# Hand-synchronised MoE, LoRA and masked-mixture kernel: per-DMA semaphores for the first token half and the start-up hand-offs around it

A Trainium2 kernel in raw Bass, reviewed for correctness before it was run.

## The reference

~~~python
import numpy as np
import jax
import jax.numpy as jnp
def _softmax(x, axis=-1):
    return jax.nn.softmax(x, axis=axis)
def _gelu(x):
    return jax.nn.gelu(x, approximate=True)
def _silu(x):
    return jax.nn.silu(x)
def _sigmoid(x):
    return jax.nn.sigmoid(x)
def _layernorm(x, axis=-1, eps=1e-05):
    m = jnp.mean(x, axis=axis, keepdims=True)
    v = jnp.var(x, axis=axis, keepdims=True)
    return (x - m) / jnp.sqrt(v + eps)
def _scatter_add(tgt, idx, src, axis=0):
    return tgt.at[idx].add(src)
def _segment_sum(src, seg, n):
    return jax.ops.segment_sum(src, seg, n)
kernel_name = 'mk_cond_resid_d4_seqx_r4_97d714'
def setup_inputs(seed: int=0):
    np.random.seed(seed)
    _w = jnp.asarray
    def _rec_inputs():
        import jax
        import jax.numpy as jnp
        _rk = jax.random.key(seed)
        x = 7.22e-05 + 1 * jax.random.normal(jax.random.fold_in(_rk, 1), (2, 1024, 256), jnp.float32)
        _lenS = 1024 - jax.random.randint(jax.random.fold_in(_rk, 7), (2,), 0, max(1, 1024 // 4) + 1, jnp.int32)
        _lenS2 = 1024 - jax.random.randint(jax.random.fold_in(_rk, 8), (2,), 0, max(1, 1024 // 4) + 1, jnp.int32)
        cond_8 = -0.104238 + 1.01173 * jax.random.normal(jax.random.fold_in(_rk, 11), (2, 8), jnp.float32)
        return (x, cond_8)
    x, cond_8 = _rec_inputs()
    def _L0_cond_setup():
        import jax, jax.numpy as jnp
        import numpy as np
        TOP_K = 2
        NUM_MOE_LAYERS = 12
        def _gemma_mlp(x, gate_w, up_w, down_w):
            g = jnp.einsum('bsh,hi->bsi', x, gate_w)
            u = jnp.einsum('bsh,hi->bsi', x, up_w)
            return jnp.einsum('bsi,ih->bsh', jax.nn.gelu(g, approximate=True) * u, down_w)
        key = jax.random.key(seed)
        ks = jax.random.split(key, 8)
        B, S, H, I, E = (32, 64, 256, 1024, 8)
        std = 0.02
        return {'x': jax.random.normal(ks[0], (B, S, H), jnp.float32), 'router_logits': jax.random.normal(ks[1], (B, E), jnp.float32), 'skill_gate': jax.random.normal(ks[2], (E, H, I), jnp.float32) * std, 'skill_up': jax.random.normal(ks[3], (E, H, I), jnp.float32) * std, 'skill_down': jax.random.normal(ks[4], (E, I, H), jnp.float32) * std, 'shared_gate': jax.random.normal(ks[5], (H, I), jnp.float32) * std, 'shared_up': jax.random.normal(ks[6], (H, I), jnp.float32) * std, 'shared_down': jax.random.normal(ks[7], (I, H), jnp.float32) * std}
    _L0_cond_all = _L0_cond_setup()
    _L0_cond_in = {k: v for k, v in _L0_cond_all.items() if k in ('skill_gate', 'skill_up', 'skill_down', 'shared_gate', 'shared_up', 'shared_down')}
    del _L0_cond_all
    def _L1_cond_setup():
        import jax, jax.numpy as jnp
        import numpy as np
        R = 16
        ALPHA = 32.0
        SCALING = ALPHA / R
        key = jax.random.key(seed)
        ks = jax.random.split(key, 6)
        B, T, C, O, E = (16, 375, 256, 256, 8)
        x = jax.random.normal(ks[0], (B, T, C), dtype=jnp.float32)
        w = jax.random.uniform(ks[1], (B, E), dtype=jnp.float32)
        W_base = jax.random.normal(ks[2], (O, C), dtype=jnp.float32) * 0.02
        b_base = jax.random.normal(ks[3], (O,), dtype=jnp.float32) * 0.02
        As = jax.random.normal(ks[4], (E, R, C), dtype=jnp.float32) * 0.02
        Bs = jax.random.normal(ks[5], (E, O, R), dtype=jnp.float32) * 0.02
        return {'x': x, 'w': w, 'W_base': W_base, 'b_base': b_base, 'As': As, 'Bs': Bs}
    _L1_cond_all = _L1_cond_setup()
    _L1_cond_in = {k: v for k, v in _L1_cond_all.items() if k in ('W_base', 'b_base', 'As', 'Bs')}
    del _L1_cond_all
    def _L2_cond_setup():
        import jax, jax.numpy as jnp
        import numpy as np
        key = jax.random.key(seed)
        k1, k2, k3, k4, k5 = jax.random.split(key, 5)
        B, N, T, O, G = (32, 64, 256, 256, 8)
        x = jax.random.normal(k1, (B, N, T), dtype=jnp.float32)
        y = jax.random.uniform(k2, (B, G), dtype=jnp.float32)
        weight = jax.random.normal(k3, (G, O, T), dtype=jnp.float32) * (1.0 / np.sqrt(T))
        mask = jax.random.uniform(k4, (O, T), dtype=jnp.float32)
        bias = jax.random.normal(k5, (O,), dtype=jnp.float32)
        return {'x': x, 'y': y, 'weight': weight, 'mask': mask, 'bias': bias}
    _L2_cond_all = _L2_cond_setup()
    _L2_cond_in = {k: v for k, v in _L2_cond_all.items() if k in ('weight', 'mask', 'bias')}
    del _L2_cond_all
    def _L3_cond_setup():
        import jax, jax.numpy as jnp
        import numpy as np
        key = jax.random.key(seed)
        k1, k2, k3, k4, k5 = jax.random.split(key, 5)
        B, N, T, O, G = (32, 64, 256, 256, 8)
        x = jax.random.normal(k1, (B, N, T), dtype=jnp.float32)
        y = jax.random.uniform(k2, (B, G), dtype=jnp.float32)
        weight = jax.random.normal(k3, (G, O, T), dtype=jnp.float32) * (1.0 / np.sqrt(T))
        mask = jax.random.uniform(k4, (O, T), dtype=jnp.float32)
        bias = jax.random.normal(k5, (O,), dtype=jnp.float32)
        return {'x': x, 'y': y, 'weight': weight, 'mask': mask, 'bias': bias}
    _L3_cond_all = _L3_cond_setup()
    _L3_cond_in = {k: v for k, v in _L3_cond_all.items() if k in ('weight', 'mask', 'bias')}
    del _L3_cond_all
    return {'x': x, 'cond_8': cond_8, 'L0_cond_skill_gate': _L0_cond_in['skill_gate'], 'L0_cond_skill_up': _L0_cond_in['skill_up'], 'L0_cond_skill_down': _L0_cond_in['skill_down'], 'L0_cond_shared_gate': _L0_cond_in['shared_gate'], 'L0_cond_shared_up': _L0_cond_in['shared_up'], 'L0_cond_shared_down': _L0_cond_in['shared_down'], 'L1_cond_W_base': _L1_cond_in['W_base'], 'L1_cond_b_base': _L1_cond_in['b_base'], 'L1_cond_As': _L1_cond_in['As'], 'L1_cond_Bs': _L1_cond_in['Bs'], 'L2_cond_weight': _L2_cond_in['weight'], 'L2_cond_mask': _L2_cond_in['mask'], 'L2_cond_bias': _L2_cond_in['bias'], 'L3_cond_weight': _L3_cond_in['weight'], 'L3_cond_mask': _L3_cond_in['mask'], 'L3_cond_bias': _L3_cond_in['bias']}
def reference(x, cond_8, L0_cond_skill_gate, L0_cond_skill_up, L0_cond_skill_down, L0_cond_shared_gate, L0_cond_shared_up, L0_cond_shared_down, L1_cond_W_base, L1_cond_b_base, L1_cond_As, L1_cond_Bs, L2_cond_weight, L2_cond_mask, L2_cond_bias, L3_cond_weight, L3_cond_mask, L3_cond_bias):
    import jax
    import jax.numpy as jnp
    def _L0_cond_ref(x, router_logits, skill_gate, skill_up, skill_down, shared_gate, shared_up, shared_down):
        import jax, jax.numpy as jnp
        import numpy as np
        TOP_K = 2
        NUM_MOE_LAYERS = 12
        def _gemma_mlp(x, gate_w, up_w, down_w):
            g = jnp.einsum('bsh,hi->bsi', x, gate_w)
            u = jnp.einsum('bsh,hi->bsi', x, up_w)
            return jnp.einsum('bsi,ih->bsh', jax.nn.gelu(g, approximate=True) * u, down_w)
        B = x.shape[0]
        E = skill_gate.shape[0]
        rw = jax.nn.softmax(router_logits.astype(jnp.float32), axis=-1)
        w, sel = jax.lax.top_k(rw, TOP_K)
        w = w / w.sum(axis=-1, keepdims=True)
        w = w.astype(x.dtype)
        scale = 1.0 / NUM_MOE_LAYERS
        w = scale * w + (1.0 - scale) * jax.lax.stop_gradient(w)
        dense_w = jnp.zeros((B, E), x.dtype).at[jnp.arange(B)[:, None], sel].add(w)
        def step(acc, params):
            g, u, d, we = params
            return (acc + we[:, None, None] * _gemma_mlp(x, g, u, d), None)
        out, _ = jax.lax.scan(step, jnp.zeros_like(x), (skill_gate, skill_up, skill_down, dense_w.T))
        out = out + _gemma_mlp(x, shared_gate, shared_up, shared_down)
        return out
    def _L1_cond_ref(x, w, W_base, b_base, As, Bs):
        import jax, jax.numpy as jnp
        import numpy as np
        R = 16
        ALPHA = 32.0
        SCALING = ALPHA / R
        out = jnp.einsum('btc,oc->bto', x, W_base) + b_base
        h = jnp.einsum('btc,erc->bter', x, As)
        lora = jnp.einsum('bter,eor,be->bto', h, Bs, w)
        return out + lora * SCALING
    def _L2_cond_ref(x, y, weight, mask, bias):
        import jax, jax.numpy as jnp
        import numpy as np
        masked_w = weight * mask[None, :, :]
        w_bot = jnp.einsum('bg,got->bot', y, masked_w)
        return jnp.einsum('bnt,bot->bno', x, w_bot) + bias
    def _L3_cond_ref(x, y, weight, mask, bias):
        import jax, jax.numpy as jnp
        import numpy as np
        masked_w = weight * mask[None, :, :]
        w_bot = jnp.einsum('bg,got->bot', y, masked_w)
        return jnp.einsum('bnt,bot->bno', x, w_bot) + bias
    x = x + _L0_cond_ref(x, cond_8, L0_cond_skill_gate, L0_cond_skill_up, L0_cond_skill_down, L0_cond_shared_gate, L0_cond_shared_up, L0_cond_shared_down)
    x = x + _L1_cond_ref(x, cond_8, L1_cond_W_base, L1_cond_b_base, L1_cond_As, L1_cond_Bs)
    x = x + _L2_cond_ref(x, cond_8, L2_cond_weight, L2_cond_mask, L2_cond_bias)
    x = x + _L3_cond_ref(x, cond_8, L3_cond_weight, L3_cond_mask, L3_cond_bias)
    return x
_drawn_inputs = setup_inputs
def setup_inputs(seed=0):
    import zlib
    import numpy as np
    out = dict(_drawn_inputs(seed))
    spreads = {}
    factors = {'L1_cond_b_base': 3.615}
    for name, (base, spread) in spreads.items():
        noise = np.random.default_rng([zlib.crc32(name.encode()), seed]).standard_normal(out[name].shape)
        drawn = base * np.exp(spread * noise) if base else spread * noise
        out[name] = jnp.asarray(drawn.astype(out[name].dtype))
    for name, factor in factors.items():
        out[name] = (out[name] * factor).astype(out[name].dtype)
    return out
~~~

## The kernel before

This version failed with a semaphore race:

~~~text
SemaphoreRace: Activation (I-629) waits for semaphore $106 x_first_in >= 16, which can be met by Activation (I-622) (incremented it to 16) and also by Activation (I-623) (incremented it to 32): on hardware the wait may pass after either.
~~~

~~~python
from contextlib import ExitStack
import concourse.bass as bass
import concourse.mybir as mybir
P = 128
F32 = mybir.dt.float32
F32R = mybir.dt.float32r
BF16 = mybir.dt.bfloat16
U32 = mybir.dt.uint32
ALU = mybir.AluOpType
ACT = mybir.ActivationFunctionType
AX = mybir.AxisListType
BATCHES = 2
TOKENS = 1024
HID = 256
INNER = 1024
EXPERTS = 8
GROUPS = 8
RANK = 16
TOP_K = 2
MOE_LAYERS = 12
OPERANDS = 8
LORA_SCALING = 32.0 / RANK
KT = HID // P
TN = 512
HALVES = TOKENS // TN
CPE = INNER // P
SHARED = EXPERTS
JOBS = 1 + TOP_K
CHUNKS = JOBS * CPE
PAIRS = CHUNKS // 2
PPE = CPE // 2
WARM_UP = 12
FOLD_PAIR = 8
GU = 2 * KT * P
def bass_moe_lora_masked_mixtures(nc, xT, cond, w_gate_up, w_down, w_base, lora_a, lora_b,
                                  mix2, mask2, mix3, mask3, biases, outT):
    with ExitStack() as ctx:
        def sb(name, shape, dt=F32):
            return ctx.enter_context(nc.sbuf_tensor(name, shape, dt))
        def bank(name):
            return ctx.enter_context(nc.psum_tensor(name, [P, TN], F32))
        def sem(name):
            return ctx.enter_context(nc.semaphore(name))
        def halves(name, shape):
            return sb(name + "_high", shape, F32R), sb(name + "_low", shape, F32R)
        def parts(name, shape):
            return sb(name, shape), *halves(name, shape)
        x = sb("x", [P, BATCHES, KT, TOKENS])
        x_high = sb("x_high", [P, BATCHES, KT, TOKENS], F32R)
        x_low = sb("x_low", [P, BATCHES, KT, TOKENS], F32R)
        gu_raw = sb("gu_raw", [P, 2, GU])
        gu_high = sb("gu_high", [P, 2, GU], F32R)
        gu_low = sb("gu_low", [P, 2, GU], F32R)
        dn_raw = sb("dn_raw", [P, 2, HID])
        dn_high = sb("dn_high", [P, 2, HID], F32R)
        dn_low = sb("dn_low", [P, 2, HID], F32R)
        gelu = sb("gelu", [P, HALVES, TN])
        hidden = sb("hidden", [P, HALVES, TN])
        h_high = sb("h_high", [P, 2, HALVES, TN], F32R)
        h_low = sb("h_low", [P, 2, HALVES, TN], F32R)
        zeros = sb("zeros", [P, P + TN], BF16)
        y = sb("y", [P, KT, TOKENS])
        logits = sb("logits", [P, BATCHES, EXPERTS])
        top = sb("top", [P, BATCHES, EXPERTS])
        pick = sb("pick", [P, BATCHES, EXPERTS], U32)
        pick_safe = sb("pick_safe", [P, BATCHES, EXPERTS], U32)
        neg_max = sb("neg_max", [P, BATCHES])
        prob = sb("prob", [P, BATCHES, EXPERTS])
        prob_sum = sb("prob_sum", [P, BATCHES])
        top_w = sb("top_w", [P, BATCHES, TOP_K])
        top_scaled = sb("top_scaled", [P, BATCHES, TOP_K])
        pair_weight = sb("pair_weight", [P, BATCHES * PAIRS])
        lora_w = sb("lora_w", [P, BATCHES])
        lora_w2 = sb("lora_w2", [P, BATCHES])
        la = sb("la", [P, HID])
        la_w, la_w_high, la_w_low = parts("la_w", [P, BATCHES, HID])
        lb, lb_high, lb_low = parts("lb", [P, HID])
        eye = sb("eye", [P, KT, HID])
        base = sb("base", [P, KT, HID])
        m2 = sb("m2", [P, KT, HID])
        m3 = sb("m3", [P, KT, HID])
        g2 = sb("g2", [P, GROUPS, KT * HID])
        g3 = sb("g3", [P, GROUPS, KT * HID])
        term = sb("term", [P, KT * HID])
        bias, bias_high, bias_low = parts("bias", [P, KT, 4])
        square = [P, BATCHES, KT, HID]
        a2, a2_high, a2_low = parts("a2", square)
        r3, r3_high, r3_low = parts("r3", square)
        product = sb("product", square)
        a1_high, a1_low = halves("a1", square)
        r23_high, r23_low = halves("r23", square)
        fold_high, fold_low = halves("fold", square)
        bias_out = sb("bias_out", [P, BATCHES, KT])
        gate = [bank(f"gate{i}") for i in range(HALVES)]
        up = [bank(f"up{i}") for i in range(HALVES)]
        acc = [[bank(f"acc{k}_{t}") for t in range(HALVES)] for k in range(KT)]
        cond_in = sem("cond_in")
        lora_w_in = sem("lora_w_in")
        x_in = [[sem(f"x_in{b}_{t}") for t in range(HALVES)] for b in range(BATCHES)]
        x_first_in = sem("x_first_in")
        gu_in = [sem(f"gu_in{i}") for i in range(2)]
        dn_in = [sem(f"dn_in{i}") for i in range(2)]
        mix2_in = sem("mix2_in")
        mix3_in = sem("mix3_in")
        small_in = sem("small_in")
        zeros_done = sem("zeros_done")
        weights_filled = sem("weights_filled")
        top_done = sem("top_done")
        pick_found = sem("pick_found")
        pick_done = sem("pick_done")
        neg_done = sem("neg_done")
        exp_done = sem("exp_done")
        route_step = sem("route_step")
        xh_first = sem("xh_first")
        xl_first = sem("xl_first")
        xh_done = sem("xh_done")
        xl_done = sem("xl_done")
        guh_done = sem("guh_done")
        gul_done = sem("gul_done")
        dnh_done = sem("dnh_done")
        dnl_done = sem("dnl_done")
        gate_done = sem("gate_done")
        up_done = sem("up_done")
        gelu_done = sem("gelu_done")
        h_done = sem("h_done")
        hh_done = sem("hh_done")
        hl_done = sem("hl_done")
        down_done = sem("down_done")
        pool_step = sem("pool_step")
        la_done = sem("la_done")
        base_done = sem("base_done")
        mixes_done = sem("mixes_done")
        fold_mm = sem("fold_mm")
        fold_out = sem("fold_out")
        operand_high = sem("operand_high")
        operand_low = sem("operand_low")
        x1_done = sem("x1_done")
        x1h_done = sem("x1h_done")
        x1l_done = sem("x1l_done")
        final_mm = sem("final_mm")
        final_out = sem("final_out")
        stored = sem("stored")
        block = ctx.enter_context(nc.Block())
        @block.sync
        def _(sp):
            def load(slot, expert, chunk, turn):
                if turn is not None:
                    sp.wait_ge(guh_done, 2 * turn - 1 + slot)
                    sp.wait_ge(gul_done, 2 * turn - 1 + slot)
                sp.dma_start(gu_raw[:, slot, :], w_gate_up[expert, chunk]).then_inc(gu_in[slot], 16)
                if turn is not None:
                    sp.wait_ge(dnh_done, 2 * turn - 1 + slot)
                    sp.wait_ge(dnl_done, 2 * turn - 1 + slot)
                sp.dma_start(dn_raw[:, slot, :], w_down[expert, chunk]).then_inc(dn_in[slot], 16)
            load(0, SHARED, 0, None)
            load(1, SHARED, 1, None)
            for t in range(HALVES):
                sp.dma_start(x[:, 1, :, t * TN:(t + 1) * TN], xT[1, t]).then_inc(x_in[1][t], 16)
            for dst, src in ((la, lora_a), (lb, lora_b), (base, w_base), (m2, mask2), (m3, mask3), (bias, biases)):
                sp.dma_start(dst[:], src).then_inc(small_in, 16)
            load(0, SHARED, 2, 1)
            load(1, SHARED, 3, 1)
            sp.dma_start(g2[:, :, :], mix2).then_inc(mix2_in, 16)
            with sp.Fori(2, PPE) as p:
                load(0, SHARED, 2 * p, p)
                load(1, SHARED, 2 * p + 1, p)
            sp.dma_start(g3[:, :, :], mix3).then_inc(mix3_in, 16)
            sp.wait_ge(pick_done, 1)
            for b in range(BATCHES):
                for j in range(b == 0, JOBS):
                    if j == 0:
                        expert = SHARED
                    else:
                        expert = sp.value_load(pick_safe[0:1, b, j - 1:j], min_val=0, max_val=EXPERTS - 1)
                    first = b * PAIRS + j * PPE
                    with sp.Fori(0, PPE) as p:
                        load(0, expert, 2 * p, p + first)
                        load(1, expert, 2 * p + 1, p + first)
            b = BATCHES - 1
            for n in range(KT * HALVES):
                t, k = n // KT, n % KT
                sp.wait_ge(final_out, 1 + n + KT * HALVES * b)
                sp.dma_start(outT[b, k, :, t * TN:(t + 1) * TN], y[:, k, t * TN:(t + 1) * TN]).then_inc(stored, 16)
            sp.wait_ge(stored, 16 * BATCHES * HALVES * KT)
        @block.gpsimd
        def _(pool):
            steps = 0
            def step(ins):
                nonlocal steps
                steps += 1
                ins.then_inc(pool_step, 1)
                pool.wait_ge(pool_step, steps)
            for b in range(BATCHES):
                pool.dma_start(lora_w[:, b:b + 1],
                               cond[b].unsqueeze(1).to_broadcast([EXPERTS, RANK])
                               ).then_inc(lora_w_in, 16)
            step(pool.memset(eye[:], 0.0))
            for k in range(KT):
                step(pool.affine_select(out=eye[:, k, :], in_=eye[:, k, :], compare_op=ALU.not_equal, fill=1.0,
                                        base=k * P, pattern=[[-1, HID]], channel_multiplier=1))
            pool.wait_ge(cond_in, 16)
            pool.wait_ge(lora_w_in, 16 * BATCHES)
            pool.wait_ge(small_in, 16 * 6)
            step(pool.tensor_scalar(lora_w2[:], lora_w[:], LORA_SCALING, 0.0, ALU.mult, ALU.add))
            for b in range(BATCHES):
                pool.tensor_scalar(la_w[:, b, :], la[:], lora_w2[:, b:b + 1], 0.0, ALU.mult, ALU.add
                                   ).then_inc(la_done, 1)
            pool.tensor_tensor(base[:], base[:], eye[:], ALU.add).then_inc(base_done, 1)
            for mix, mask, out, arrived in ((g2, m2, a2, mix2_in), (g3, m3, r3, mix3_in)):
                pool.wait_ge(arrived, 16)
                for b in range(BATCHES):
                    dst = out[:, b].rearrange("p k n -> p (k n)")
                    step(pool.tensor_scalar(dst, mix[:, 0, :], logits[:, b, 0:1], 0.0, ALU.mult, ALU.add))
                    for g in range(1, GROUPS):
                        step(pool.tensor_scalar(term[:], mix[:, g, :], logits[:, b, g:g + 1], 0.0, ALU.mult, ALU.add))
                        step(pool.tensor_tensor(dst, dst, term[:], ALU.add))
                    step(pool.tensor_tensor(out[:, b], out[:, b], mask[:], ALU.mult))
                    pool.tensor_tensor(out[:, b], out[:, b], eye[:], ALU.add).then_inc(mixes_done, 1)
            for b in range(BATCHES - 1):
                for t in range(HALVES):
                    for k in range(KT):
                        pool.wait_ge(final_out, 1 + k + KT * (t + HALVES * b))
                        pool.dma_start(outT[b, k, :, t * TN:(t + 1) * TN],
                                       y[:, k, t * TN:(t + 1) * TN]).then_inc(stored, 16)
            pool.wait_ge(stored, 16 * BATCHES * HALVES * KT)
        @block.scalar
        def _(act):
            act.dma_start(logits[:].rearrange("p b e -> p (b e)"),
                          cond.rearrange("b e -> (b e)").unsqueeze(0).to_broadcast([P, BATCHES * EXPERTS])
                          ).then_inc(cond_in, 16)
            for k in range(KT):
                act.dma_start(x[:, 0, k, 0:TN], xT[0, 0, :, k, :]).then_inc(x_first_in, 16)
            act.dma_start(x[:, 0, :, TN:], xT[0, 1]).then_inc(x_in[0][1], 16)
            def operand(high, whole):
                act.copy(high[:], whole[:]).then_inc(operand_high, 1)
            def split_x_high(b, t):
                act.wait_ge(x_in[b][t], 16)
                act.copy(x_high[:, b, :, t * TN:(t + 1) * TN],
                         x[:, b, :, t * TN:(t + 1) * TN]).then_inc(xh_done, 1)
            def split_gate_up(slot, c, turn):
                act.wait_ge(gu_in[slot], 16 * turn + 16)
                if not isinstance(c, int) or c >= 2:
                    act.wait_ge(up_done, 2 * c - 2)
                act.copy(gu_high[:, slot, :], gu_raw[:, slot, :]).then_inc(guh_done, 1)
            def split_down(slot, c, turn):
                act.wait_ge(dn_in[slot], 16 * turn + 16)
                if not isinstance(c, int) or c >= 2:
                    act.wait_ge(down_done, 2 * c - 2)
                act.copy(dn_high[:, slot, :], dn_raw[:, slot, :]).then_inc(dnh_done, 1)
            def gelu_step(s, t, early=False):
                act.wait_ge(gate_done, s + 1)
                if not early:
                    act.wait_ge(h_done, s - 1)
                act.activation(gelu[:, t, :], gate[t][:], ACT.Gelu_apprx_tanh).then_inc(gelu_done, 1)
            def hidden_high(s, slot, t, early=False):
                act.wait_ge(h_done, s + 1)
                if not early:
                    act.wait_ge(down_done, s - 3)
                act.copy(h_high[:, slot, t, :], hidden[:, t, :]).then_inc(hh_done, 1)
            def chunk(c, slot, turn, last=False, early=False, before=None, after=None):
                if before:
                    before(0)
                gelu_step(2 * c, 0, early and c == 0)
                if not last:
                    split_gate_up(1 - slot, c + 1, turn + slot)
                hidden_high(2 * c, slot, 0, early)
                if after:
                    after(0)
                if before:
                    before(1)
                gelu_step(2 * c + 1, 1, early and c == 0)
                split_down(slot, c, turn)
                hidden_high(2 * c + 1, slot, 1, early)
                if after:
                    after(1)
            def x1_high(b, t):
                for k in range(KT):
                    act.wait_ge(x1_done, 1 + k + KT * (t + HALVES * b))
                    act.copy(x_high[:, b, k, t * TN:(t + 1) * TN],
                             x[:, b, k, t * TN:(t + 1) * TN]).then_inc(x1h_done, 1)
            def finish(b):
                for t in range(HALVES):
                    for k in range(KT):
                        n = k + KT * (t + HALVES * b)
                        act.wait_ge(final_mm, n + 1)
                        if b > 0:
                            act.wait_ge(stored, 16 * KT * HALVES * b)
                        act.activation(y[:, k, t * TN:(t + 1) * TN], acc[k][t][:], ACT.Identity,
                                       bias=bias_out[:, b, k:k + 1]).then_inc(final_out, 1)
            act.wait_ge(neg_done, 1)
            for b in range(BATCHES):
                act.activation(prob[:, b, :], top[:, b, :], ACT.Exp, bias=neg_max[:, b:b + 1]).then_inc(exp_done, 1)
            for k in range(KT):
                act.wait_ge(x_first_in, 16 * (k + 1))
                act.copy(x_high[:, 0, k, 0:TN], x[:, 0, k, 0:TN]).then_inc(xh_first, 1)
            split_x_high(0, 1)
            chunk(0, 0, 0, early=True)
            chunk(1, 1, 0, early=True)
            for t in range(HALVES):
                split_x_high(1, t)
            with act.Fori(1, FOLD_PAIR - 1) as p:
                chunk(2 * p, 0, p)
                chunk(2 * p + 1, 1, p)
            c = 2 * (FOLD_PAIR - 1)
            def loaded_operands(t):
                if t == 0:
                    act.wait_ge(la_done, BATCHES)
                    act.wait_ge(small_in, 16 * 6)
                    operand(la_w_high, la_w)
                    operand(lb_high, lb)
                    operand(bias_high, bias)
                else:
                    act.wait_ge(mixes_done, 2 * BATCHES)
                    operand(a2_high, a2)
            chunk(c, 0, FOLD_PAIR - 1, before=loaded_operands)
            chunk(c + 1, 1, FOLD_PAIR - 1, before=lambda t: t == 0 and operand(r3_high, r3))
            def split_product(n):
                act.wait_ge(fold_out, BATCHES * n)
                operand((a1_high, r23_high, fold_high)[n - 1], product)
            chunk(c + 2, 0, FOLD_PAIR, before=lambda t: split_product(t + 1))
            chunk(c + 3, 1, FOLD_PAIR, before=lambda t: t == 0 and split_product(3))
            with act.Fori(FOLD_PAIR + 1, PAIRS) as p:
                chunk(2 * p, 0, p)
                chunk(2 * p + 1, 1, p)
            for b in range(1, BATCHES):
                p0 = b * PAIRS
                chunk(2 * p0, 0, p0, after=lambda t: x1_high(b - 1, t))
                chunk(2 * p0 + 1, 1, p0)
                finish(b - 1)
                with act.Fori(p0 + 1, p0 + PAIRS - 1) as p:
                    chunk(2 * p, 0, p)
                    chunk(2 * p + 1, 1, p)
            chunk(BATCHES * CHUNKS - 2, 0, BATCHES * PAIRS - 1)
            chunk(BATCHES * CHUNKS - 1, 1, BATCHES * PAIRS - 1, last=True)
            for t in range(HALVES):
                x1_high(BATCHES - 1, t)
            finish(BATCHES - 1)
        @block.vector
        def _(dve):
            steps = 0
            def step(ins):
                nonlocal steps
                steps += 1
                ins.then_inc(route_step, 1)
                dve.wait_ge(route_step, steps)
            def split_x_low(b, t):
                dve.wait_ge(xh_done, t + HALVES * b)
                dve.tensor_tensor(x_low[:, b, :, t * TN:(t + 1) * TN], x[:, b, :, t * TN:(t + 1) * TN],
                                  x_high[:, b, :, t * TN:(t + 1) * TN].bitcast(F32), ALU.subtract
                                  ).then_inc(xl_done, 1)
            def split_gate_up(slot, c):
                dve.wait_ge(guh_done, c + 1)
                if not isinstance(c, int) or c >= 2:
                    dve.wait_ge(up_done, 2 * c - 2)
                dve.tensor_tensor(gu_low[:, slot, :], gu_raw[:, slot, :], gu_high[:, slot, :].bitcast(F32),
                                  ALU.subtract).then_inc(gul_done, 1)
            def split_down(slot, c):
                dve.wait_ge(dnh_done, c + 1)
                if not isinstance(c, int) or c >= 2:
                    dve.wait_ge(down_done, 2 * c - 2)
                dve.tensor_tensor(dn_low[:, slot, :], dn_raw[:, slot, :], dn_high[:, slot, :].bitcast(F32),
                                  ALU.subtract).then_inc(dnl_done, 1)
            def hidden_step(s, t, p, early=False):
                dve.wait_ge(gelu_done, s + 1)
                dve.wait_ge(up_done, s + 1)
                if not early:
                    dve.wait_ge(hl_done, s - 1)
                dve.scalar_tensor_tensor(hidden[:, t, :], gelu[:, t, :], pair_weight[:, bass.ds(p, 1)],
                                         up[t][:], ALU.mult, ALU.mult).then_inc(h_done, 1)
            def hidden_low(s, slot, t, early=False):
                dve.wait_ge(hh_done, s + 1)
                if not early:
                    dve.wait_ge(down_done, s - 3)
                dve.tensor_tensor(h_low[:, slot, t, :], hidden[:, t, :], h_high[:, slot, t, :].bitcast(F32),
                                  ALU.subtract).then_inc(hl_done, 1)
            def chunk(c, slot, p, last=False, early=False, before=None, after=None):
                if before:
                    before(0)
                hidden_step(2 * c, 0, p, early and c == 0)
                if not last:
                    split_gate_up(1 - slot, c + 1)
                hidden_low(2 * c, slot, 0, early)
                if after:
                    after(0)
                if before:
                    before(1)
                hidden_step(2 * c + 1, 1, p, early and c == 0)
                split_down(slot, c)
                hidden_low(2 * c + 1, slot, 1, early)
                if after:
                    after(1)
            def x1(b, t):
                c = (b + 1) * CHUNKS
                if b == BATCHES - 1:
                    dve.wait_ge(down_done, 2 * c - 2 * (1 - t))
                else:
                    dve.wait_ge(down_done, 2 * c - 1 + t)
                for k in range(KT):
                    dve.tensor_tensor(x[:, b, k, t * TN:(t + 1) * TN], acc[k][t][:],
                                      x[:, b, k, t * TN:(t + 1) * TN], ALU.add).then_inc(x1_done, 1)
                for k in range(KT):
                    dve.wait_ge(x1h_done, 1 + k + KT * (t + HALVES * b))
                    dve.tensor_tensor(x_low[:, b, k, t * TN:(t + 1) * TN], x[:, b, k, t * TN:(t + 1) * TN],
                                      x_high[:, b, k, t * TN:(t + 1) * TN].bitcast(F32), ALU.subtract
                                      ).then_inc(x1l_done, 1)
            dve.memset(zeros[:], 0.0).then_inc(zeros_done, 1)
            dve.memset(pair_weight[:], 1.0).then_inc(weights_filled, 1)
            dve.wait_ge(cond_in, 16)
            for b in range(BATCHES):
                dve.max(top[:, b, :], logits[:, b, :]).then_inc(top_done, 1)
            dve.wait_ge(top_done, BATCHES)
            dve.tensor_scalar(neg_max[:], top[:, :, 0], -1.0, None, ALU.mult).then_inc(neg_done, 1)
            for b in range(BATCHES):
                dve.max_index(pick[:, b, :], top[:, b, :], logits[:, b, :]).then_inc(pick_found, 1)
            dve.wait_ge(pick_found, BATCHES)
            dve.tensor_scalar(pick_safe[:], pick[:], float(EXPERTS - 1), None, ALU.min).then_inc(pick_done, 1)
            dve.wait_ge(gu_in[0], 16)
            dve.tensor_copy(gu_high[:, 0, :], gu_raw[:, 0, :]).then_inc(guh_done, 1)
            split_gate_up(0, 0)
            for k in range(KT):
                dve.wait_ge(xh_first, k + 1)
                dve.tensor_tensor(x_low[:, 0, k, 0:TN], x[:, 0, k, 0:TN], x_high[:, 0, k, 0:TN].bitcast(F32),
                                  ALU.subtract).then_inc(xl_first, 1)
            split_x_low(0, 1)
            def router_weights(t):
                if t == 1:
                    dve.wait_ge(exp_done, BATCHES)
                    step(dve.reduce_sum(prob_sum[:], prob[:], AX.X))
                    step(dve.reciprocal(prob_sum[:], prob_sum[:]))
                    for b in range(BATCHES):
                        step(dve.tensor_scalar(top_w[:, b, :], prob[:, b, 0:TOP_K], prob_sum[:, b:b + 1], None,
                                               ALU.mult))
                    step(dve.reduce_sum(prob_sum[:], top_w[:], AX.X))
                    step(dve.reciprocal(prob_sum[:], prob_sum[:]))
                    for b in range(BATCHES):
                        step(dve.tensor_scalar(top_w[:, b, :], top_w[:, b, :], prob_sum[:, b:b + 1], None, ALU.mult))
            def pair_weights():
                scale = 1.0 / MOE_LAYERS
                step(dve.tensor_scalar(top_scaled[:], top_w[:], scale, None, ALU.mult))
                step(dve.scalar_tensor_tensor(top_w[:], top_w[:], 1.0 - scale, top_scaled[:], ALU.mult, ALU.add))
                for b in range(BATCHES):
                    for j in range(TOP_K):
                        a = b * PAIRS + (1 + j) * PPE
                        step(dve.tensor_scalar(pair_weight[:, a:a + PPE], pair_weight[:, a:a + PPE],
                                               top_w[:, b, j:j + 1], None, ALU.mult))
            dve.wait_ge(weights_filled, 1)
            chunk(0, 0, 0, early=True, after=router_weights)
            chunk(1, 1, 0, early=True, after=lambda t: split_x_low(1, t))
            pair_weights()
            with dve.Fori(1, FOLD_PAIR - 1) as p:
                chunk(2 * p, 0, p)
                chunk(2 * p + 1, 1, p)
            operands = 0
            def operand(low, whole, high):
                nonlocal operands
                operands += 1
                dve.wait_ge(operand_high, operands)
                dve.tensor_tensor(low[:], whole[:], high[:].bitcast(F32), ALU.subtract).then_inc(operand_low, 1)
            def loaded_operands(t):
                if t == 0:
                    operand(la_w_low, la_w, la_w_high)
                    operand(lb_low, lb, lb_high)
                    operand(bias_low, bias, bias_high)
                else:
                    operand(a2_low, a2, a2_high)
            c = 2 * (FOLD_PAIR - 1)
            chunk(c, 0, FOLD_PAIR - 1, before=loaded_operands)
            chunk(c + 1, 1, FOLD_PAIR - 1, before=lambda t: t == 0 and operand(r3_low, r3, r3_high))
            def fold_stage(n, t):
                dve.wait_ge(fold_mm, n)
                if n == 1:
                    dve.wait_ge(base_done, 1)
                elif n < 4:
                    dve.wait_ge(operand_low, 4 + n)
                for b, pbank in enumerate((gate[t], up[t])):
                    whole = pbank[:].rearrange("p (k n) -> p k n", k=KT)
                    if n == 1:
                        ins = dve.tensor_tensor(product[:, b], whole, base[:], ALU.add)
                    elif n == 4:
                        ins = dve.tensor_tensor(bias_out[:, b, :], pbank[:, 0:2 * KT:2], bias[:, :, 2], ALU.add)
                    else:
                        ins = dve.tensor_copy(product[:, b], whole)
                    ins.then_inc(fold_out, 1)
                if n < 4:
                    low, high = ((a1_low, a1_high), (r23_low, r23_high), (fold_low, fold_high))[n - 1]
                    operand(low, product, high)
            chunk(2 * FOLD_PAIR, 0, FOLD_PAIR, before=lambda t: fold_stage(1 + t, t))
            chunk(2 * FOLD_PAIR + 1, 1, FOLD_PAIR, before=lambda t: fold_stage(3 + t, t))
            with dve.Fori(FOLD_PAIR + 1, PAIRS) as p:
                chunk(2 * p, 0, p)
                chunk(2 * p + 1, 1, p)
            for b in range(1, BATCHES):
                p0 = b * PAIRS
                chunk(2 * p0, 0, p0, after=lambda t: x1(b - 1, t))
                chunk(2 * p0 + 1, 1, p0)
                with dve.Fori(p0 + 1, p0 + PAIRS - 1) as p:
                    chunk(2 * p, 0, p)
                    chunk(2 * p + 1, 1, p)
            chunk(BATCHES * CHUNKS - 2, 0, BATCHES * PAIRS - 1)
            chunk(BATCHES * CHUNKS - 1, 1, BATCHES * PAIRS - 1, last=True)
            for t in range(HALVES):
                x1(BATCHES - 1, t)
        @block.tensor
        def _(pe):
            def three_passes(out, parts, start, stop):
                n = len(parts)
                for i, (w_high, w_low, v_high, v_low) in enumerate(parts):
                    pe.matmul(out, w_high, v_high, start=start and i == 0, stop=False)
                    pe.matmul(out, w_high, v_low, start=False, stop=False)
                    ins = pe.matmul(out, w_low, v_high, start=False, stop=stop and i == n - 1)
                return ins
            def gate_up(c, t, slot, b, early=False):
                s = 2 * c + t
                if t == 0:
                    pe.wait_ge(guh_done, c + 1)
                    pe.wait_ge(gul_done, c + 1)
                if not early:
                    pe.wait_ge(h_done, s - 1)
                for j, (out, done) in enumerate(((gate[t], gate_done), (up[t], up_done))):
                    parts = []
                    for k in range(KT):
                        w = slice((j * KT + k) * P, (j * KT + k + 1) * P)
                        v = slice(t * TN, (t + 1) * TN)
                        parts.append((gu_high[:, slot, w], gu_low[:, slot, w], x_high[:, b, k, v], x_low[:, b, k, v]))
                    three_passes(out[:], parts, True, True).then_inc(done, 1)
            def down(c, t, slot, first=False, last=False):
                s = 2 * c + t
                pe.wait_ge(dnl_done, c + 1)
                pe.wait_ge(hh_done, s + 1)
                pe.wait_ge(hl_done, s + 1)
                for m in range(KT):
                    w = slice(m * P, (m + 1) * P)
                    ins = three_passes(acc[m][t][:], [(dn_high[:, slot, w], dn_low[:, slot, w],
                                                       h_high[:, slot, t, :], h_low[:, slot, t, :])], first, last)
                ins.then_inc(down_done, 1)
            def final(b):
                pe.wait_ge(operand_low, OPERANDS)
                for t in range(HALVES):
                    pe.wait_ge(x1l_done, KT * (t + 1 + HALVES * b))
                    v = slice(t * TN, (t + 1) * TN)
                    for m in range(KT):
                        w = slice(m * P, (m + 1) * P)
                        three_passes(acc[m][t][:], [(fold_high[:, b, k, w], fold_low[:, b, k, w],
                                                     x_high[:, b, k, v], x_low[:, b, k, v]) for k in range(KT)],
                                     True, True).then_inc(final_mm, 1)
            def pair(p, b):
                for slot in range(2):
                    for t in range(HALVES):
                        gate_up(2 * p + slot, t, slot, b)
                        down(2 * p + slot - 1, t, 1 - slot)
            def fold_products(n, s, t):
                pe.wait_ge(h_done, s - 1)
                pe.wait_ge(operand_low, (3, 5, 7, 7)[n - 1])
                for b, out in enumerate((gate[t], up[t])):
                    for m in range(KT):
                        w = slice(m * P, (m + 1) * P)
                        block_out = out[:, m * HID:(m + 1) * HID]
                        if n == 1:
                            parts = [(lb_high[:, w], lb_low[:, w], la_w_high[:, b, :], la_w_low[:, b, :])]
                        elif n == 2:
                            parts = [(a2_high[:, b, k, w], a2_low[:, b, k, w], r3_high[:, b, k, :], r3_low[:, b, k, :])
                                     for k in range(KT)]
                        elif n == 3:
                            parts = [(a1_high[:, b, k, w], a1_low[:, b, k, w], r23_high[:, b, k, :],
                                      r23_low[:, b, k, :]) for k in range(KT)]
                        else:
                            block_out = out[:, 2 * m:2 * m + 2]
                            parts = [(r23_high[:, b, k, w], r23_low[:, b, k, w], bias_high[:, k, 0:2],
                                      bias_low[:, k, 0:2]) for k in range(KT)]
                            parts += [(r3_high[:, b, k, w], r3_low[:, b, k, w], bias_high[:, k, 1:3],
                                       bias_low[:, k, 1:3]) for k in range(KT)]
                        ins = three_passes(block_out, parts, True, True)
                ins.then_inc(fold_mm, 1)
            pe.wait_ge(zeros_done, 1)
            for _ in range(WARM_UP):
                pe.matmul(gate[0][:], zeros[:, 0:P], zeros[:, P:], start=True, stop=True)
            pe.wait_ge(xl_first, KT)
            gate_up(0, 0, 0, 0, early=True)
            pe.wait_ge(xl_done, 1)
            gate_up(0, 1, 0, 0, early=True)
            for t in range(HALVES):
                gate_up(1, t, 1, 0)
                down(0, t, 0, first=True)
            with pe.Fori(1, FOLD_PAIR) as p:
                pair(p, 0)
            for n, (slot, t) in enumerate(((0, 0), (0, 1), (1, 0), (1, 1))):
                c = 2 * FOLD_PAIR + slot
                fold_products(n + 1, 2 * c + t, t)
                down(c - 1, t, 1 - slot)
                pe.wait_ge(fold_out, BATCHES * (n + 1))
                gate_up(c, t, slot, 0)
            with pe.Fori(FOLD_PAIR + 1, PAIRS) as p:
                pair(p, 0)
            for b in range(1, BATCHES):
                c = b * CHUNKS
                pe.wait_ge(xl_done, HALVES * (b + 1) - 1)
                for t in range(HALVES):
                    gate_up(c, t, 0, b)
                    down(c - 1, t, 1, last=True)
                for t in range(HALVES):
                    gate_up(c + 1, t, 1, b)
                final(b - 1)
                for t in range(HALVES):
                    pe.wait_ge(final_out, KT * (t + 1 + HALVES * (b - 1)))
                    down(c, t, 0, first=True)
                with pe.Fori(b * PAIRS + 1, (b + 1) * PAIRS - (b == BATCHES - 1)) as p:
                    pair(p, b)
            b, c = BATCHES - 1, BATCHES * CHUNKS - 2
            for t in range(HALVES):
                gate_up(c, t, 0, b)
                down(c - 1, t, 1)
            gate_up(c + 1, 0, 1, b)
            down(c, 0, 0)
            gate_up(c + 1, 1, 1, b)
            down(c + 1, 0, 1, last=True)
            down(c, 1, 0)
            down(c + 1, 1, 1, last=True)
            final(BATCHES - 1)
_OUT = (BATCHES, KT, P, TOKENS)
def kernel(x, cond_8, L0_cond_skill_gate, L0_cond_skill_up, L0_cond_skill_down, L0_cond_shared_gate,
           L0_cond_shared_up, L0_cond_shared_down, L1_cond_W_base, L1_cond_b_base, L1_cond_As, L1_cond_Bs,
           L2_cond_weight, L2_cond_mask, L2_cond_bias, L3_cond_weight, L3_cond_mask, L3_cond_bias):
    import numpy as np
    import concourse.bacc as bacc
    from concourse.bass_utils import run_bass_kernel_spmd
    def experts(skill, shared):
        return np.concatenate([np.asarray(skill), np.asarray(shared)[None]])
    def feature_rows(a):
        return np.swapaxes(a.reshape(*a.shape[:-2], KT, P, a.shape[-1]), -3, -2)
    def chunks(w):
        return feature_rows(w).reshape(EXPERTS + 1, P, KT, CPE, P).transpose(0, 3, 1, 2, 4)
    gates = chunks(experts(L0_cond_skill_gate, L0_cond_shared_gate))
    ups = chunks(experts(L0_cond_skill_up, L0_cond_shared_up))
    gate_up = np.stack([gates, ups], axis=3).reshape(EXPERTS + 1, CPE, P, GU)
    down = experts(L0_cond_skill_down, L0_cond_shared_down).reshape(EXPERTS + 1, CPE, P, HID)
    xT = feature_rows(np.asarray(x).transpose(0, 2, 1)).reshape(BATCHES, P, KT, HALVES, TN).transpose(0, 3, 1, 2, 4)
    def groups_rows(w):
        return feature_rows(np.asarray(w)).transpose(1, 0, 2, 3).reshape(P, GROUPS, KT * HID)
    arrays = {
        "xT": xT,
        "cond": np.asarray(cond_8),
        "w_gate_up": gate_up,
        "w_down": down,
        "w_base": feature_rows(np.asarray(L1_cond_W_base)),
        "lora_a": np.asarray(L1_cond_As).reshape(EXPERTS * RANK, HID),
        "lora_b": np.asarray(L1_cond_Bs).transpose(0, 2, 1).reshape(EXPERTS * RANK, HID),
        "mix2": groups_rows(L2_cond_weight),
        "mask2": feature_rows(np.asarray(L2_cond_mask)),
        "mix3": groups_rows(np.asarray(L3_cond_weight).transpose(0, 2, 1)),
        "mask3": feature_rows(np.asarray(L3_cond_mask).T),
        "biases": np.stack([np.asarray(v).reshape(KT, P) for v in (L1_cond_b_base, L2_cond_bias, L3_cond_bias,
                                                                   L3_cond_bias)]).transpose(2, 1, 0),
    }
    nc = bacc.Bacc("TRN2", target_bir_lowering=False, num_devices=1)
    sent, args = {}, []
    for name, a in arrays.items():
        sent[name] = np.ascontiguousarray(a)
        args.append(nc.dram_tensor(name, a.shape, mybir.dt.from_np(a.dtype), kind="ExternalInput").ap())
    args.append(nc.dram_tensor("outT", _OUT, F32, kind="ExternalOutput").ap())
    bass_moe_lora_masked_mixtures(nc, *args)
    got = run_bass_kernel_spmd(nc, [sent], core_ids=[0]).results[0]["outT"]
    return got.reshape(BATCHES, HID, TOKENS).transpose(0, 2, 1)
~~~

## The change

The first half of batch 0's tokens arrives in two DMAs, one per feature tile, so that splitting into high and low float32r parts can start as soon as the first tile lands. The change gives each DMA its own semaphore, `x_first_in[k]`, and each ACT copy waits for 16 on the semaphore of its own tile. The rest of the pipeline stays as it was: ACT makes high parts, DVE makes low parts and gated hidden values, PE does three-pass matmuls, Pool mixes the masked weights, and SP streams the expert chunks.

~~~diff
--- before.py
+++ after.py
@@ -96,9 +96,9 @@
         acc = [[bank(f"acc{k}_{t}") for t in range(HALVES)] for k in range(KT)]
         cond_in = sem("cond_in")
         lora_w_in = sem("lora_w_in")
         x_in = [[sem(f"x_in{b}_{t}") for t in range(HALVES)] for b in range(BATCHES)]
-        x_first_in = sem("x_first_in")
+        x_first_in = [sem(f"x_first_in{k}") for k in range(KT)]
         gu_in = [sem(f"gu_in{i}") for i in range(2)]
         dn_in = [sem(f"dn_in{i}") for i in range(2)]
         mix2_in = sem("mix2_in")
         mix3_in = sem("mix3_in")
@@ -228,9 +228,9 @@
             act.dma_start(logits[:].rearrange("p b e -> p (b e)"),
                           cond.rearrange("b e -> (b e)").unsqueeze(0).to_broadcast([P, BATCHES * EXPERTS])
                           ).then_inc(cond_in, 16)
             for k in range(KT):
-                act.dma_start(x[:, 0, k, 0:TN], xT[0, 0, :, k, :]).then_inc(x_first_in, 16)
+                act.dma_start(x[:, 0, k, 0:TN], xT[0, 0, :, k, :]).then_inc(x_first_in[k], 16)
             act.dma_start(x[:, 0, :, TN:], xT[0, 1]).then_inc(x_in[0][1], 16)
             def operand(high, whole):
                 act.copy(high[:], whole[:]).then_inc(operand_high, 1)
             def split_x_high(b, t):
@@ -290,9 +290,9 @@
             act.wait_ge(neg_done, 1)
             for b in range(BATCHES):
                 act.activation(prob[:, b, :], top[:, b, :], ACT.Exp, bias=neg_max[:, b:b + 1]).then_inc(exp_done, 1)
             for k in range(KT):
-                act.wait_ge(x_first_in, 16 * (k + 1))
+                act.wait_ge(x_first_in[k], 16)
                 act.copy(x_high[:, 0, k, 0:TN], x[:, 0, k, 0:TN]).then_inc(xh_first, 1)
             split_x_high(0, 1)
             chunk(0, 0, 0, early=True)
             chunk(1, 1, 0, early=True)
~~~

## The check

The check is the build for the chip, then a run in the instruction-level simulator with its race detector on. The run must end, and the outputs must be finite and agree with the reference within bounds. The ways it can end:

A. it passes
B. a data race: two accesses to the same memory (SBUF, PSUM or DRAM) that nothing orders, a PSUM bank conflict among them
C. a semaphore race: a wait that different increments can meet, or an increment or clear that is not ordered with a wait and can change what the wait sees
D. deadlock or hang: instructions wait on each other for ever, whether the build finds the cycle, the simulator stops, or the run times out
E. NaN or inf turns up in an output or on the way
F. wrong values: finite, but they differ from the reference by more than the check allows
G. a read of memory that was never written or still holds another tile's data, or an access out of bounds
H. the build refuses the kernel: no space, an operand or instruction that the hardware rules do not allow, or a check of the builder such as low-precision accumulation
I. the chip stops the program with an error

## The review, before the run

**The changed semaphores.** `x_first_in[k]` receives one increment of 16 from one DMA and has one wait, `act.wait_ge(x_first_in[k], 16)`. No second increment can meet that wait, so the reported race is gone. The chain `xh_first` 1, 2, then `xl_first` 2, then `pe.wait_ge(xl_first, KT)` orders both tiles before `gate_up(0, 0, ...)`.

**Other DMA semaphores.**
- `small_in` is waited at 96 of 96 and `lora_w_in` at 32 of 32, so every DMA is needed.
- `gu_in` and `dn_in` issue a new load only after `guh_done`/`gul_done` or `dnh_done`/`dnl_done` show the slot was consumed.
- `guh_done` is raised first by DVE, then by ACT. ACT's first increment follows `gate_done >= 1`, hence PE's wait on `guh_done >= 1`, so the two are ordered.
- `stored >= 64` needs all four Pool stores. SP's stores follow `final_out`, which follows that wait.

**Buffers and banks.**
- `gate`/`up` reuse is guarded by `h_done >= s - 1`, and the fold by `fold_out`.
- `h_high`/`h_low` reuse is guarded by `down_done >= s - 3`.
- The reordered tail gives `down_done` 94 and 96 for `x1(1, 0)` and `x1(1, 1)`, which matches the PE order.
- PSUM uses 8 banks. SBUF is about 208,700 bytes per partition, under 208 KiB, and the change does not touch it.
- The fold algebra and the bias columns check out, and `pair_weight` offsets match the job order.

**Start-up order between ACT and DVE.** This deserves the least trust. `xh_done` is raised only in `split_x_high`. ACT runs `split_x_high(0, 1)` (count 1), then `chunk(0, ...)`, then all of `chunk(1, 1, 0, early=True)`, and only then `split_x_high(1, t)` (counts 2 and 3).

DVE runs `chunk(1, 1, 0, early=True, after=lambda t: split_x_low(1, t))`. Its `chunk` calls `after(0)` between `hidden_low(2 * c, ...)` and `hidden_step(2 * c + 1, ...)`. With c = 1, the sequence is:

1. DVE finishes `hidden_step(2)`, so `h_done` is 3. It finishes `hidden_low(2)` and enters `split_x_low(1, 0)`, which waits for `xh_done >= 0 + 2*1 = 2`. The count is 1.
2. ACT finishes `hidden_high(2)`. `gelu_step(3, 1)` passes, because PE can run `gate_up(1, 1)` with `h_done >= 2`. `split_down(1, 1, 0)` passes as well.
3. ACT reaches `hidden_high(3, 1, 1, early=True)`, which waits for `h_done >= 4`. The `early` flag drops only the `down_done` wait.
4. The fourth `h_done` comes from `hidden_step(3)`, which DVE issues only after `after(0)` returns. The second `xh_done` comes from `split_x_high(1, 0)`, which ACT issues only after `hidden_high(3)`.

Each engine waits for an instruction behind the other's wait, and both queues are in order. No other engine raises `h_done` or `xh_done`, so timing cannot release it.

The rest then stalls. PE stops in `down(1, 0)` on `dnl_done >= 2`. SP stops in `load(1, SHARED, 3, 1)` on the same count, so `mix2` is never sent and Pool waits on `mix2_in`.

The earlier race was reported at ACT's first x copies, well before chunk 1, so it would have hidden this cycle. The cycle was present before the change and the change does not affect it. Moving `split_x_high(1, t)` into ACT's `after` slot of chunk 1 would match DVE's order.

**Before that point** come, among other steps, the router reductions, the first loads and chunk 0. The router's same-engine dependencies are covered by `top_done`, `pick_found` and `route_step`, and DVE's read of ACT's `prob` by `exp_done`. No earlier failure was found.

Chances: A 3%, B 2%, C 3%, D 89%, E 0.5%, F 1%, G 0.5%, H 0.5%, I 0.5%.
Forecast: D

## The result

The version deadlocked.

~~~text
DeadlockException: Deadlock detected!
simulate(): machine quiescent with 21 timeline(s) still parked — deadlock:
  core 0 I-1182: parked on SemWait { wait: SyncWait { sync_type: semaphore, id: 125, ant_name: Some("xh_done"), wait_mode: sem_ge_imm, wait_value: Some(2), wait_reg: None }, receive_overhead_ns: 7 }
  core 0 I-1185: parked on DeviceAcquire { device: Engine { engine: DVE, component: WAIT_STAGE }, role: OTHER, parts: DeviceParts { mask: 65535, mode: 0 } }
  core 0 I-2696: parked on SemWait { wait: SyncWait { sync_type: semaphore, id: 130, ant_name: Some("dnl_done"), wait_mode: sem_ge_reg, wait_value: None, wait_reg: Some("PE_tmp_1776") }, receive_overhead_ns: 12 }
  core 0 I-477: parked on SemWait { wait: SyncWait { sync_type: semaphore, id: 112, ant_name: Some("mix2_in"), wait_mode: sem_ge_imm, wait_value: Some(16), wait_reg: None }, receive_overhead_ns: 35 }
  core 0 I-479: parked on DeviceAcquire { device: Engine { engine: Pool, component: WAIT_STAGE }, role: OTHER, parts: DeviceParts { mask: 65535, mode: 0 } }
  core 0 I-481: parked on DeviceAcquire { device: Engine { engine: Pool, component: WAIT_STAGE }, role: OTHER, parts: DeviceParts { mask: 65535, mode: 0 } }
  core 0 I-483: parked on DeviceAcquire { device: Engine { engine: Pool, component: WAIT_STAGE }, role: OTHER, parts: DeviceParts { mask: 65535, mode: 0 } }
  core 0 I-485: parked on DeviceAcquire { device: Engine { engine: Pool, component: WAIT_STAGE }, role: OTHER, parts: DeviceParts { mask: 65535, mode: 0 } }
  core 0 I-487: parked on DeviceAcquire { device: Engine { engine: Pool, component: WAIT_STAGE }, role: OTHER, parts: DeviceParts { mask: 65535, mode: 0 } }
  core 0 I-489: parked on DeviceAcquire { device: Engine { engine: Pool, component: WAIT_STAGE }, role: OTHER, parts: DeviceParts { mask: 65535, mode: 0 } }
  core 0 I-491: parked on DeviceAcquire { device: Engine { engine: Pool, component: WAIT_STAGE }, role: OTHER, parts: DeviceParts { mask: 65535, mode: 0 } }
  core 0 I-493: parked on DeviceAcquire { device: Engine { engine: Pool, component: WAIT_STAGE }, role: OTHER, parts: DeviceParts { mask: 65535, mode: 0 } }
  core 0 I-501: parked on DeviceAcquire { device: Engine { engine: Pool, component: ISSUE_QUEUE }, role: OTHER, parts: DeviceParts { mask: 65535, mode: 0 } }
  core 0 I-660: parked on SemWait { wait: SyncWait { sync_type: semaphore, id: 134, ant_name: Some("h_done"), wait_mode: sem_ge_imm, wait_value: Some(4), wait_reg: None }, receive_overhead_ns: 8 }
  core 0 I-662: parked on DeviceAcqu
~~~

## The repair

A later version passed the same check. Against the failing version:

~~~diff
--- before.py
+++ after.py
@@ -140,6 +140,7 @@
         final_mm = sem("final_mm")
         final_out = sem("final_out")
         stored = sem("stored")
+        last_stored = sem("last_stored")
         block = ctx.enter_context(nc.Block())
         @block.sync
         def _(sp):
@@ -180,8 +181,9 @@
             for n in range(KT * HALVES):
                 t, k = n // KT, n % KT
                 sp.wait_ge(final_out, 1 + n + KT * HALVES * b)
-                sp.dma_start(outT[b, k, :, t * TN:(t + 1) * TN], y[:, k, t * TN:(t + 1) * TN]).then_inc(stored, 16)
-            sp.wait_ge(stored, 16 * BATCHES * HALVES * KT)
+                sp.dma_start(outT[b, k, :, t * TN:(t + 1) * TN], y[:, k, t * TN:(t + 1) * TN]
+                             ).then_inc(last_stored, 16)
+            sp.wait_ge(last_stored, 16 * HALVES * KT)
         @block.gpsimd
         def _(pool):
             steps = 0
@@ -222,7 +224,7 @@
                         pool.wait_ge(final_out, 1 + k + KT * (t + HALVES * b))
                         pool.dma_start(outT[b, k, :, t * TN:(t + 1) * TN],
                                        y[:, k, t * TN:(t + 1) * TN]).then_inc(stored, 16)
-            pool.wait_ge(stored, 16 * BATCHES * HALVES * KT)
+            pool.wait_ge(stored, 16 * (BATCHES - 1) * HALVES * KT)
         @block.scalar
         def _(act):
             act.dma_start(logits[:].rearrange("p b e -> p (b e)"),
@@ -295,9 +297,7 @@
                 act.copy(x_high[:, 0, k, 0:TN], x[:, 0, k, 0:TN]).then_inc(xh_first, 1)
             split_x_high(0, 1)
             chunk(0, 0, 0, early=True)
-            chunk(1, 1, 0, early=True)
-            for t in range(HALVES):
-                split_x_high(1, t)
+            chunk(1, 1, 0, early=True, after=lambda t: split_x_high(1, t))
             with act.Fori(1, FOLD_PAIR - 1) as p:
                 chunk(2 * p, 0, p)
                 chunk(2 * p + 1, 1, p)
~~~

## Which parts matter

Each of these was run through the same check:

- only the part of the repair at lines 143 to 143 (from `block = ctx.enter_context(nc.Block())`) of the failing version: deadlocked, as before
- only the part of the repair at lines 225 to 225 (from `pool.wait_ge(stored, 16 * BATCHES * HALVES * KT)`) of the failing version: deadlocked, as before
- the repair without its part at lines 225 to 225 (from `pool.wait_ge(stored, 16 * BATCHES * HALVES * KT)`) of the failing version: deadlocked, as before
- the repair without its part at lines 298 to 300 (from `chunk(1, 1, 0, early=True)`) of the failing version: deadlocked, as before

## Why

**The fault.** ACT and DVE do the batch 1 token split at different points: DVE inside chunk 1, ACT after it.

ACT's order:

- `chunk(1, 1, 0, early=True)` runs to its end first.
- Inside it, `hidden_high(2 * c + 1, slot, 1, early)` with c = 1 executes `act.wait_ge(h_done, s + 1)`, which is `h_done >= 4`.
- The loop over `split_x_high(1, t)` comes after that. It raises `xh_done` to 2 and then 3.

DVE's order:

- `chunk(1, 1, 0, early=True, after=lambda t: split_x_low(1, t))` calls `after(0)` between `hidden_low(2 * c, slot, 0, early)` and `hidden_step(2 * c + 1, 1, p, early and c == 0)`.
- `after(0)` executes `dve.wait_ge(xh_done, t + HALVES * b)`, which is 0 + 2·1 = 2.
- `hidden_step(3)`, the source of the fourth `h_done`, comes after that wait.

**How the message arises.**

1. `split_x_high(0, 1)` has made `xh_done` 1. Chunk 0 and the first half of chunk 1 have made `h_done` 3.
2. DVE enters `split_x_low(1, 0)` and parks. This is I-1182, `xh_done` with wait value 2.
3. ACT passes `gelu_step(3, 1)`, which needs `h_done >= 2`, and `split_down(1, 1, 0)`. It then parks in `hidden_high(3, ...)`. This is I-660, `h_done` with wait value 4.
4. ACT's second `xh_done` is queued behind its wait, and DVE's fourth `h_done` is queued behind its own. Nothing else raises either semaphore.

The other parked engines follow.

- DVE has raised `dnl_done` once, because `split_down(1, 1)` also comes after `hidden_step(3)`.
- PE finishes the two `down(0, t, ...)` calls, which need 1. In the first trip of `pe.Fori(1, FOLD_PAIR)` it passes `gate_up(2, 0)`, whose `guh_done` and `gul_done` are 3. It then stops in `down(1, 0)`, which needs `dnl_done >= 2`. That matches I-2696, a register wait.
- By the code, SP stops in `load(1, SHARED, 3, 1)` on the same count, before it sends `mix2`. Pool therefore parks on `mix2_in >= 16`, I-477. SP's own line is not in the part of the message that is printed.

The diff under review did not create the cycle. These lines are the same in the version before it, which was reported for a race at ACT's earlier x copies.

**The repair.** The curing lines are those at 298 to 300: `chunk(1, 1, 0, early=True, after=lambda t: split_x_high(1, t))`. ACT now raises `xh_done` to 2 after `hidden_high(2)` and before `gelu_step(3)`. That releases DVE to issue `hidden_step(3)`. `after(1)` on both engines pairs the count of 3 in the same way. The order itself is now free of the cycle, so this is a cure. The whole repair without this part deadlocked.

**The `last_stored` lines** do not touch this cycle. In the failing version `stored` receives 4 · 16 from Pool and 4 · 16 from SP by the code, so by the counts alone both waits for 128 are reachable. Adding the semaphore alone (line 143) or lowering Pool's wait alone (line 225) left the deadlock.

The repair without line 225 also deadlocked. It contains the change at 298 to 300, so the cycle above is not in it, and the counts give a different reason. With SP's stores moved to `last_stored`, `stored` stops at 64 while Pool would still wait for 128. That shows the pieces of the split belong together. It does not show that the split was needed.

**Not settled.** The change at 298 to 300 alone, which is the repair without the whole `last_stored` group, was not run. Whether the check would object to the shared `stored` once the deadlock is gone is therefore open.

## On a chip

It would hang on a chip too: ACT and DVE each take their instructions in order, and the two semaphore waits can never be met whatever the timing. The Trainium skill's page "Debugging Trainium Hangs" lists an unsatisfiable set of semaphore waits among the causes of a kernel hang, and such a run ends in an execution timeout; no run on a chip is shown.

## The review in hindsight

The forecast was right, and so was the cause. The deciding step was expanding `chunk` on both engines for c = 1 and placing the waits in queue order: "Each engine waits for an instruction behind the other's wait, and both queues are in order." Its two waits, `xh_done >= 2` and `h_done >= 4`, are those of I-1182 and I-660. Its predicted stalls of PE on `dnl_done` and Pool on `mix2_in` appear in the message as well.

The review also noticed that `early` drops only the `down_done` wait in `hidden_high`, so the wait on `h_done` stays. The move it proposed is the repair's change at lines 298 to 300 of the failing version.

It passed the shared `stored` semaphore as ordered, while the repair splits it. No run shows whether that judgement was wrong.

## What to carry to other kernels

When one engine's work is hooked into the middle of a stage, check that the engine it depends on does its half at the matching place in its own queue. Here a producer that ran one half-stage later closed a cycle. Write out both queues for the first trips with the actual counts, and ask of each wait whether its increment lies behind a wait of the other engine. A repair of an early race says nothing about later code, so trace past the point where the last run stopped. When stores move to another semaphore, change every wait that counted them in the same edit.
